# A change to a kernel

A Trainium2 kernel in raw Bass. Each change is traced through the code before it is run; then its result is given, and at the end why.

## The inputs

From the reference program:

~~~python
kernel_name = 'mk_gnn_preln_d1_gnn_r8_89997f'
_drawn_inputs = setup_inputs
def setup_inputs(seed: int=0):
    np.random.seed(seed)
    _w = jnp.asarray
    def _rec_inputs():
        import jax
        import jax.numpy as jnp
        _gk = jax.random.key(seed)
        x = -0.0009044 + 1 * jax.random.normal(jax.random.fold_in(_gk, 1), (12500, 32), jnp.float32)
        _s = jax.random.randint(jax.random.fold_in(_gk, 2), (200000,), 0, 12500, jnp.int32)
        _d = jax.random.randint(jax.random.fold_in(_gk, 3), (200000,), 0, 12500, jnp.int32)
        _loop = jnp.arange(12500, dtype=jnp.int32)
        src = jnp.concatenate([_s, _d, _loop])
        dst = jnp.concatenate([_d, _s, _loop])
        _o = jnp.argsort(dst, stable=True)
        src = src[_o]
        dst = dst[_o]
        edge_attr_32 = 0.000196303 + 1.00016 * jax.random.normal(jax.random.fold_in(_gk, 11), (412500, 32), jnp.float32)
        return (x, src, dst, edge_attr_32)
    x, src, dst, edge_attr_32 = _rec_inputs()
    def _L0_gnn_setup():
        import jax, jax.numpy as jnp
        import numpy as np
        N_NODES = 6250
        N_EDGES = 100000
        X_DIM = 32
        E_DIM = 32
        HID = 64
        OUT = 32
        key = jax.random.key(seed)
        ks = jax.random.split(key, 6)
        x = jax.random.normal(ks[0], (N_NODES, X_DIM), dtype=jnp.float32)
        edge_index = jax.random.randint(ks[1], (2, N_EDGES), 0, N_NODES, dtype=jnp.int64)
        edge_attr = jax.random.normal(ks[2], (N_EDGES, E_DIM), dtype=jnp.float32)
        in_dim = 2 * X_DIM + E_DIM
        W1 = jax.random.normal(ks[3], (in_dim, HID), dtype=jnp.float32) * (1.0 / np.sqrt(in_dim))
        b1 = jnp.zeros((HID,), dtype=jnp.float32)
        W2 = jax.random.normal(ks[4], (HID, OUT), dtype=jnp.float32) * (1.0 / np.sqrt(HID))
        b2 = jnp.zeros((OUT,), dtype=jnp.float32)
        return {'x': x, 'edge_index': edge_index, 'edge_attr': edge_attr, 'W1': W1, 'b1': b1, 'W2': W2, 'b2': b2}
    _L0_gnn_all = _L0_gnn_setup()
    _L0_gnn_in = {k: v for k, v in _L0_gnn_all.items() if k in ('W1', 'b1', 'W2', 'b2')}
    del _L0_gnn_all
    return {'x': x, 'src': src, 'dst': dst, 'edge_attr_32': edge_attr_32, 'L0_gnn_W1': _L0_gnn_in['W1'], 'L0_gnn_b1': _L0_gnn_in['b1'], 'L0_gnn_W2': _L0_gnn_in['W2'], 'L0_gnn_b2': _L0_gnn_in['b2']}
def setup_inputs(seed=0):
    import zlib
    import numpy as np
    out = dict(_drawn_inputs(seed))
    spreads = {'L0_gnn_b1': (0.0, 0.1), 'L0_gnn_b2': (0.0, 0.1)}
    factors = {}
    for name, (base, spread) in spreads.items():
        noise = np.random.default_rng([zlib.crc32(name.encode()), seed]).standard_normal(out[name].shape)
        drawn = base * np.exp(spread * noise) if base else spread * noise
        out[name] = jnp.asarray(drawn.astype(out[name].dtype))
    for name, factor in factors.items():
        out[name] = (out[name] * factor).astype(out[name].dtype)
    return out
~~~

## The kernel

This version passes the check below. Parts that the changes do not touch are left out, as marked.

~~~python
from contextlib import ExitStack
import concourse.bass as bass
from concourse import mybir
F32 = mybir.dt.float32
F32R = mybir.dt.float32r
F16 = mybir.dt.float16
BF16 = mybir.dt.bfloat16
I32 = mybir.dt.int32
U32 = mybir.dt.uint32
ALU = mybir.AluOpType
ACT = mybir.ActivationFunctionType
AX = mybir.AxisListType
P = 128
Q = 4
COLS = 8
CE = P * COLS
RING = 8
PRE = 3
LAG = 2
AHEAD = 4
MIX = P
GROUP = 8
KEYS = 4
WIN = 64
ANY = P * Q
OUT_PART = 28
EPS = 1e-5
def gnn_layer(nc, x, src, dst, edge_attr, W1, b1, W2, b2, out):
    N, D = x.shape
    E = src.shape[0]
    HID = W1.shape[1]
    C = -(-E // CE)
    LAST = E - CE
    T = -(-N // P)
    TAIL = N - (T - 1) * P
    TG = -(-T // Q)
    NB = -(-C // P)
    NP_ROWS = T * P + WIN
    BATCHES = (C - PRE) // 2
    CLASSES = -(-T // GROUP)
    ONE_TILE = T - GROUP * (CLASSES - 1) <= Q
    assert ONE_TILE
    assert D == 32 and HID == 64 and W2.shape[1] == D and (C - PRE) % RING == 0
    FULLP = N // T
    REST = N - FULLP * T
    assert FULLP < P
    h_dram = nc.dram_tensor("h_rows", (N, D), F32, kind="Internal").ap()
    term_dram = nc.dram_tensor("term_rows", (NP_ROWS, HID), F32, kind="Internal").ap()
    loc_dram = nc.dram_tensor("loc_rows", (C, CE), BF16, kind="Internal").ap()
    keep_dram = nc.dram_tensor("keep_rows", (C, CE), BF16, kind="Internal").ap()
    end_dram = nc.dram_tensor("end_rows", (C, CE), BF16, kind="Internal").ap()
    key_dram = nc.dram_tensor("key_rows", (PRE + 2 * BATCHES + 2, 2 * MIX), F16, kind="Internal").ap()
    def rows_of(b):
        return min(P, C - b * P)
    ctx = ExitStack()
    with ctx:
        def sb(name, shape, dt=F32):
            return ctx.enter_context(nc.sbuf_tensor(name, shape, dt))
        def pb(name, shape=(P, 4 * P)):
            return ctx.enter_context(nc.psum_tensor(name, list(shape), F32))
        def sem(name):
            return ctx.enter_context(nc.semaphore(name))
        best = sb("best", [P, NP_ROWS])
        h_win = sb("h_win", [P, Q * TG, D])
        hot = sb("hot", [P, CLASSES, 2 * MIX], F32R)
        table = [sb(f"table{n}", [P, Q * TG, D], F32R) for n in range(2)]
        masked = sb("masked", [P, 2, 2 * MIX])
        key_ring = sb("key_ring", [P, KEYS, 2, 2, MIX], F16)
        firsts = sb("firsts", [1, C], I32)
        feat = sb("feat", [P, RING, COLS, 2 * D])
# ... lines 71 to 82 left out
        zeros = sb("zeros", [WIN, HID])
# ... lines 84 to 90 left out
        w1_rep = sb("w1_rep", [P, HID])
# ... lines 92 to 101 left out
        any_dst_h = sb("any_dst_h", [P, Q, P])
# ... lines 103 to 111 left out
        at = T * HID
# ... lines 113 to 117 left out
            "p (a e) -> p a e", a=2) for n in range(2))
        keep_stage = keep_ring[:].rearrange("p (a q) e -> p a q e", a=2)
        key_part = [z.bitcast(I32).rearrange("p (b e) -> p b e", b=NB)
                    for z in (any_dst_h[:].rearrange("p b c -> p (b c)"), masked[:].rearrange("p t e -> p (t e)"))]
        key_stage = key_ring[:].rearrange("p k c a e -> p (k c a e)")[:, 0:NB * 2 * MIX].rearrange(
            "p (b a e) -> p b a e", b=NB, a=2)
        cent = best[:, 0:T * D].rearrange("p (t d) -> p t d", d=D)
# ... lines 125 to 133 left out
        ps_hid = pb("ps_hid")
# ... lines 135 to 149 left out
        PIECES = [(0, FULLP // 16 * 16), (FULLP // 16 * 16, FULLP)]
# ... lines 151 to 160 left out
        S = {n: sem(n) for n in s_names.split()}
# ... lines 162 to 174 left out
        NPART = FULLP + 1
        part = Q * -(-TG // 4)
        h_parts = [(a, min(a + part, T)) for a in range(0, T, part)]
        out_parts = [(a, min(a + OUT_PART, T)) for a in range(0, T, OUT_PART)]
        PER_HALF = [16 * (sum(z > a for a, z in PIECES) + (REST > t0)) for t0, _ in halves]
        EVEN = sum(PER_HALF)
        attr = edge_attr.rearrange("e f -> (e f)")
        NBD = 4 + 2 + 2 + 3 * Q
        AUX = 16 * 5
        def known(s):
            return isinstance(s, int)
        def later(i, n):
            return not known(i) or n > 0
        def steps(eng, step, after={}):
            for v in range(PRE):
                step(0, v)
                if v in after:
                    after[v]()
            with eng.Fori(0, (C - PRE) // RING) as i:
                for u in range(RING):
                    step(i, PRE + u)
        def got(slot, turn):
            per = 16 * (COLS - 1)
            return 16 * COLS + turn * per if slot < PRE else turn * per + per
        def any_steps(eng, any_step):
            with eng.Fori(0, E // ANY) as c:
                any_step(c, c * ANY)
            any_step(E // ANY, E - ANY)
# ... lines 203 to 213 left out
        def win_dmas(dma, dram, tile, to_dram, t0, t1, done):
            full = min(t1, T - 1)
            d = dram[t0 * P:full * P, :].rearrange("(t p) d -> p t d", p=P)
            s_ = tile[:, t0:full, :]
            (dma(d, s_) if to_dram else dma(s_, d)).then_inc(done, 16)
            if t1 == T:
                d = dram[(T - 1) * P:N, :]
                s_ = tile[0:TAIL, T - 1, :]
                (dma(d, s_) if to_dram else dma(s_, d)).then_inc(done, 16)
        def node_terms(eng, copy, par):
            groups = list(range(par, TG, 2))
            def take_turned(n):
                eng.wait_ge(s_ht_turned[par], n + 1)
                if n >= 2:
                    eng.wait_ge(s_term_made[par], n - 1)
                copy(turned_h[par][:, n % 2, :], ps_made[par][:, 0:P]).then_inc(s_ht_out[par], 1)
            take_turned(0)
            for n, g in enumerate(groups):
                if n + 1 < len(groups):
                    take_turned(n + 1)
                eng.wait_ge(s_term_made[par], n + 1)
                z = min(Q * g + Q, T)
                copy(term_stage[:, Q * g:z, :],
                     ps_made[par][:, 2 * P:4 * P].rearrange("p (t k) -> p t k", t=Q)[:, 0:z - Q * g, :]
                     ).then_inc(s_term_out[par], 1)
        block = ctx.enter_context(nc.Block())
        @block.sync
        def _(sp):
# ... lines 242 to 245 left out
            def load_idx(at, slot):
                sp.dma_start(idx_ring[:, slot, :].rearrange("p (b q) -> p b q", b=2),
                             src[at:at + CE].rearrange("(b p q) -> p b q", b=2, q=Q)
                             if known(at) else src[bass.ds(at, CE)].rearrange("(b p q) -> p b q", b=2, q=Q)
                             ).then_inc(s_idx[slot], 16)
            def load_key(row, slot):
                sp.dma_start(key_ring[:, slot, :, :, :].rearrange("p c a e -> p (c a e)"),
                             key_dram[bass.ds(row, 2), :].rearrange("(o c) e -> o (c e)", o=1)
                             .broadcast_to([P, 4 * MIX])).then_inc(s_key[slot], 16)
            def load_aux(s, slot):
                first = sp.value_load(firsts[0:1, bass.ds(s, 1)], min_val=0, max_val=N - 1)
                sp.dma_start(loc_ring[:, slot, :],
                             loc_dram[bass.ds(s, 1), :].rearrange("a (r e) -> (a r) e", r=2).unsqueeze(1)
                             .broadcast_to([2, WIN, ANY])).then_inc(s_aux[slot], 16)
                for b in range(2):
                    sp.dma_start(term_ring[HID * b:HID * b + HID, slot, HID * b:HID * b + HID],
                                 term_dram[bass.ds(first, WIN), :]).then_inc(s_aux[slot], 16)
                sp.dma_start(keep_ring[:, slot, :],
                             keep_dram[bass.ds(s, 1), :].rearrange("a (q c) -> (a q) c", q=Q).unsqueeze(1)
                             .broadcast_to([Q, D, 2 * P])).then_inc(s_aux[slot], 16)
                sp.dma_start(end_ring[:, slot, :], end_dram[bass.ds(s, 1), :].rearrange("a (p k) -> (a p) k", p=P)
                             ).then_inc(s_aux[slot], 16)
# ... lines 268 to 295 left out
            for b in range(NB):
# ... lines 297 to 301 left out
                sp.dma_start(end_dram[b * P:b * P + r, :], end_stage[0:r, b % 2, :]).then_inc(s_staged_out[b % 2], 16)
                sp.wait_ge(S["loc_staged"], b + 1)
                sp.dma_start(loc_dram[b * P:b * P + r, :], loc_stage[0:r, b % 2, :]).then_inc(s_staged_out[b % 2], 16)
            sp.wait_ge(S["key_staged"], 1)
            for b in range(NB):
                r = rows_of(b)
                sp.dma_start(key_dram[b * P:b * P + r, :], key_stage[0:r, b, :, :].rearrange("r a e -> r (a e)")
                             ).then_inc(S["key_stored"], 16)
            sp.wait_ge(S["zeros_ready"], 1)
            sp.dma_start(key_dram[C:C + 2, :].rearrange("c (p k) -> (c p) k", k=32), zeros[0:16, 0:16].bitcast(F16)
                         ).then_inc(S["key_stored"], 16)
            sp.dma_start(term_dram[T * P:NP_ROWS, :], zeros[:]).then_inc(S["term_stored"], 16)
            for a, z in h_parts:
                groups = -(-z // Q)
                sp.wait_ge(s_term_out[0], (groups + 1) // 2)
                sp.wait_ge(s_term_out[1], groups // 2)
                sp.dma_start(term_dram[a * P:z * P, :].rearrange("(t p) k -> p t k", p=P),
                             term_stage[:, a:z, :]).then_inc(S["term_stored"], 16)
            sp.wait_ge(S["key_stored"], 16 * (NB + 1))
            for m in range(KEYS):
                load_key(PRE + 2 * m, m)
            sp.wait_ge(S["firsts_in"], 32)
            sp.wait_ge(S["blocks_ready"], 3)
            for n in range(2):
                sp.wait_ge(s_staged_out[n], 48 * ((NB + 1 - n) // 2))
            sp.wait_ge(S["term_stored"], 16 * (1 + len(h_parts)))
            for s in range(RING - LAG):
                load_aux(s, s)
            def step(s, slot, at):
                sp.wait_ge(S["feat_turned"], s - (RING - 1))
                load_idx(at, slot)
                if not known(s) or s - LAG >= RING:
                    sp.wait_ge(S["pick_ready"], s - (LAG + RING - 1))
                load_aux(s - LAG, (slot - LAG) % RING)
            def next_key(i, n):
                sp.wait_ge(S["mask_done"], i * 8 + 2 * (n - KEYS + 2))
                load_key(i * 8 + (PRE + 2 * n), n % KEYS)
            ahead = RING + 4
            turns = (C - 1 - ahead) // RING
            for s in range(RING, ahead):
# ... lines 342 to 353 left out
                sp.wait_ge(S["pick_ready"], s - (RING - 1))
                load_aux(s, s % RING)
            next_key(0, BATCHES)
            sp.wait_ge(S["feat_turned"], C)
            win_dmas(sp.dma_start, x, x_win, False, 0, T, S["x_win_in"])
            sp.wait_ge(S["best_done"], C)
            sp.wait_ge(S["flag_ready"], 1)
            with sp.If(sp.value_load(flag[0:1, 0:1], min_val=0, max_val=1)):
                def any_step(c, at):
                    sp.wait_ge(S["any_done"], c + 1)
                    sp.dma_start(feat[:, 0, 0:Q, D:2 * D],
                                 attr[bass.ds(at * D, ANY * D)].rearrange("(p q k) -> p q k", p=P, q=Q)
                                 ).then_inc(S["any_in"], 16)
                    for n, vec in enumerate((src, dst)):
                        sp.dma_start(any_idx[:, n, :], vec[bass.ds(at, ANY)].rearrange("(p q) -> p q", q=Q)
                                     ).then_inc(S["any_in"], 16)
                    sp.dma_start(any_dst, dst[bass.ds(at, ANY)].rearrange("(a e) -> a e", a=1)
                                 ).then_inc(S["any_in"], 16)
# ... lines 372 to 377 left out
        def _(pool):
# ... lines 379 to 398 left out
            def step(i, v):
                slot = v % RING
                pool.wait_ge(s_idx[slot], (i + v // RING) * 16 + 16)
                pool.sem_inc(S["chunk_begun"], 1)
                for k in range(COLS):
                    if k != Q - 1 or (known(i) and v < PRE):
                        nc.gpsimd.indirect_dma_start(
                            feat[:, slot, k, 0:D], None, h_dram,
                            bass.IndirectOffsetOnAxis(ap=idx_ring[:, slot, k:k + 1].bitcast(U32), axis=0),
                        ).then_inc(s_gather[slot], 16)
            steps(pool, step)
            pool.wait_ge(S["flag_ready"], 1)
            with pool.If(pool.value_load(flag[0:1, 0:1], min_val=0, max_val=1)):
                def any_step(c, at):
                    pool.wait_ge(S["any_in"], c * 64 + 64)
                    pool.sem_inc(S["any_gather_begun"], 1)
                    for q in range(Q):
                        for n, to in enumerate((feat[:, 0, q, 0:D], any_dst_h[:, 0, D * q:D * q + D])):
                            nc.gpsimd.indirect_dma_start(
                                to, None, h_dram,
                                bass.IndirectOffsetOnAxis(ap=any_idx[:, n, q:q + 1].bitcast(U32), axis=0),
                            ).then_inc(s_any_gather[q], 16)
                any_steps(pool, any_step)
        @block.tensor
        def _(pe):
# ... lines 424 to 444 left out
            def turn_features(i, v):
                slot, turn = v % RING, i + v // RING
                pe.wait_ge(s_gather[slot], got(slot, turn))
                pe.wait_ge(S["attr_set"], i * RING + v + 1)
                if later(i, v):
                    pe.wait_ge(S["feat_t_ready"], i * RING + v)
                for c in range(4):
                    to = 2 * P * (c % 2) + P * (c // 2)
                    mm = pe.transpose(ps_feat[:, to:to + P],
                                      feat[:, slot, 2 * c:2 * c + 2, :].rearrange("p a k -> p (a k)"), ident[:])
                mm.then_inc(S["feat_turned"], 1)
            def first_layer(i, v):
                slot, two = v % RING, v % 2
                pe.wait_ge(S["feat_t_ready"], i * RING + v + 1)
                if later(i, v):
                    pe.wait_ge(S["hid_ready"], i * RING + v)
                pe.matmul(ps_hid[:], w1_blk[:], feat_t[:, two, :], start=True, stop=False, skip_group_check=True)
                if not known(i) or v >= PRE:
                    m, part = i * 4 + (v - PRE) // 2, (v - PRE) % 2
                    pe.wait_ge(S["mask_done"], m * 2 + 4)
                    for t in range(2):
                        pe.matmul(ps_hid[HID:P, 2 * P:3 * P], w1_rep[:], masked[:, t, MIX * part:MIX * part + MIX],
                                  start=False, stop=False, skip_group_check=True)
                pe.wait_ge(S["edge_hot_ready"], i * RING + v + 1)
                pe.wait_ge(s_aux[slot], (i + v // RING) * AUX + AUX)
                pe.matmul(ps_hid[:], term_ring[:, slot, :], edge_hot[:, two, :, :].rearrange("p b c -> p (b c)"),
                          start=False, stop=True, skip_group_check=True).then_inc(S["hid_sum"], 1)
            def second_layer(i, v):
                two = v % 2
                pe.wait_ge(S["hid_ready"], i * RING + v + 1)
                if later(i, v):
                    pe.wait_ge(S["val_ready"], i * RING + v)
                for r in range(2):
                    mm = pe.matmul(val_sums[HID * r:HID * r + HID, :], w2_blk[:],
                                   hidden[:, two, r, :, :].rearrange("p b n -> p (b n)"), start=True, stop=True,
                                   skip_group_check=True)
                mm.then_inc(S["val_sum"], 1)
            def turn_ends(i, v):
                two = v % 2
                pe.wait_ge(S["run_ready"], i * RING + v + 1)
                if later(i, v):
                    pe.wait_ge(S["ends_split"], i * RING + v)
                for b in range(2):
                    mm = pe.transpose(ps_ends[:, P * b:P * b + P], running[:, two, b, :], ident[:])
                mm.then_inc(S["ends_turned"], 1)
            def pick_ends(i, v):
                two = v % 2
                pe.wait_ge(S["ends_split"], i * RING + v + 1)
                pe.wait_ge(S["end_hot_ready"], i * RING + v + 1)
                if later(i, v):
                    pe.wait_ge(S["best_done"], i * RING + v)
                for b in range(2):
                    for half in range(2):
                        mm = pe.matmul(ps_pick, ends[half][:, two, b, :],
                                       end_hot[:, two, Q * b:Q * b + Q, :].rearrange("p q n -> p (q n)"),
                                       start=(b == 0 and half == 0), stop=(b == 1 and half == 1))
                mm.then_inc(S["pick_ready"], 1)
            def select(m, classes):
                for c in classes:
                    if c == 0:
                        pe.wait_ge(S["mask_done"], m * 2 + 2)
                    pe.wait_ge(S["hot_ready"], m * CLASSES + (c + 1))
                    for t in range(1 if c == CLASSES - 1 else 2):
                        last = CLASSES - 1 if t == 0 else CLASSES - 2
                        for half in range(2):
                            at = GROUP * c + Q * t
                            mm = pe.matmul(row_sums[t], table[half][:, at:at + Q, :].rearrange("p t d -> p (t d)"),
                                           hot[:, c, :], start=(c == 0 and t == 0 and half == 0),
                                           stop=(c == last and half == 1), skip_group_check=True)
                    mm.then_inc(S["hot_used"], 1)
            GAPS = (((0, 1), (2,), (3, 4), (5,), (6,)), ((7, 8), (9, 10), (11, 12), (), ()))
            def step(i, v):
                if not known(i) or v == PRE - 1:
                    gaps = GAPS[(v - PRE + 1) % 2]
                    m = i * 4 + (v - PRE + 1) // 2
                else:
                    gaps = ((),) * 5
                    m = 0
                if later(i, v):
                    first_layer(i, v - 1)
                select(m, gaps[0])
                if later(i, v - 1):
                    turn_ends(i, v - 2)
                select(m, gaps[1])
                turn_features(i, v)
                select(m, gaps[2])
                if later(i, v):
                    second_layer(i, v - 1)
                select(m, gaps[3])
                if later(i, v - 1):
                    pick_ends(i, v - 2)
                select(m, gaps[4])
            def turn_worst():
                pe.wait_ge(S["worst_ready"], 1)
                pe.transpose(ps_flag[0:1, :], worst[:], ident[:]).then_inc(S["flag_turned"], 1)
            for par in range(2):
                pe.wait_ge(s_term_out[par], (TG + 1 - par) // 2)
            def begin_mixed():
                turn_worst()
                pe.wait_ge(S["low_ready"], 1)
                pe.wait_ge(S["flag_ready"], 1)
            def clear_mixed():
                pe.wait_ge(S["cols_cleared"], RING)
            steps(pe, step, {1: begin_mixed, PRE - 1: clear_mixed})
            first_layer(0, C - 1)
            turn_ends(0, C - 2)
            second_layer(0, C - 1)
            pick_ends(0, C - 2)
            turn_ends(0, C - 1)
            pick_ends(0, C - 1)
            pe.wait_ge(S["flag_ready"], 1)
            with pe.If(pe.value_load(flag[0:1, 0:1], min_val=0, max_val=1)):
                def any_step(c, at):
                    for q in range(Q):
                        pe.wait_ge(s_any_gather[q], c * 32 + 32)
                    for k in range(2):
                        pe.transpose(ps_feat[:, P * k:P * k + P],
                                     feat[:, 0, 2 * k:2 * k + 2, :].rearrange("p a k -> p (a k)"), ident[:])
                    pe.transpose(ps_ends[:, 0:P], any_dst_h[:, 0, :], ident[:]).then_inc(S["any_turned"], 1)
                    pe.wait_ge(S["any_t_ready"], c * 2 + 2)
                    for k in range(2):
                        pe.matmul(ps_hid[:, P * k:P * k + P], w1_blk[:], feat_t[:, 0, P * k:P * k + P],
                                  start=True, stop=False, skip_group_check=True)
                        mm = pe.matmul(ps_hid[:, P * k:P * k + P],
                                       w1_dst[:, 2 * k:2 * k + 2, :].rearrange("p t k -> p (t k)"), running[:, 0, 0, :],
                                       start=False, stop=True, skip_group_check=True)
                    mm.then_inc(S["any_hid_sum"], 1)
                    pe.wait_ge(S["any_hid_ready"], c + 1)
                    for k in range(2):
                        mm = pe.matmul(val_sums[HID * k:HID * k + HID, 0:P], w2_blk[:],
                                       hidden[:, 0, 0, k, :], start=True, stop=True, skip_group_check=True)
                    mm.then_inc(S["any_val_sum"], 1)
# ... lines 577 to 587 left out
        def _(act):
            def load_attr(at, part):
                act.dma_start(attr_ring[:, part, :].rearrange("p (b n) -> p b n", b=2),
                              attr[bass.ds(at * D, CE * D)].rearrange("(b p n) -> p b n", b=2, p=P)
                              ).then_inc(s_attr[part], 16)
# ... lines 593 to 624 left out
            def rectify(i, v):
                act.wait_ge(S["hid_sum"], i * RING + v + 1)
                nc.scalar.activation(hidden[:, v % 2, :, :, :].rearrange("p r b n -> p (r b n)"), ps_hid[:], ACT.Relu,
                                     bias=b1_col[:, 0:1]).then_inc(S["hid_ready"], 1)
            def take_ends(i, v):
                act.wait_ge(S["ends_turned"], i * RING + v + 1)
                nc.scalar.copy(ends[0][:, v % 2, :, :], ps_ends.rearrange("p (b c) -> p b c", b=2)
                               ).then_inc(S["ends_ready"], 1)
            def take_features(i, v, at):
                act.wait_ge(S["feat_turned"], i * RING + v + 1)
                nc.scalar.copy(feat_t[:, v % 2, :], ps_feat[:]).then_inc(S["feat_t_ready"], 1)
                if not known(i) or v + RING < C:
                    set_attr(i, v + RING)
                if at is not None:
                    act.wait_ge(S["attr_set"], i * RING + v + RING + 1)
                    load_attr(at, v % AHEAD)
            def add_bias(i, v):
                act.wait_ge(S["val_sum"], i * RING + v + 1)
                if later(i, v):
                    act.wait_ge(S["run_ready"], i * RING + v)
                nc.scalar.activation(biased, val_sums, ACT.Identity, bias=b2_col[:, 0:1]).then_inc(S["val_ready"], 1)
            def step(i, v, at):
                if later(i, v):
                    rectify(i, v - 1)
                if later(i, v - 1):
                    take_ends(i, v - 2)
                take_features(i, v, at)
                if later(i, v):
                    add_bias(i, v - 1)
            act.wait_ge(S["w_in"], 16 * NBD)
            def at_of(s):
                n = s + RING + AHEAD
                return n * CE if n < C - 1 else LAST if n == C - 1 else None
# ... lines 658 to 665 left out
            for v in range(lead + RING * turns, C):
                step(0, v, at_of(v))
            rectify(0, C - 1)
            take_ends(0, C - 2)
            add_bias(0, C - 1)
            take_ends(0, C - 1)
            act.wait_ge(S["flag_ready"], 1)
            with act.If(act.value_load(flag[0:1, 0:1], min_val=0, max_val=1)):
                def any_step(c, at):
                    act.wait_ge(S["any_turned"], c + 1)
                    nc.scalar.copy(feat_t[:, 0, 0:2 * P], ps_feat[:, 0:2 * P]).then_inc(S["any_t_ready"], 1)
                    nc.scalar.copy(running[:, 0, 0, :], ps_ends[:, 0:P]).then_inc(S["any_t_ready"], 1)
                    act.wait_ge(S["any_hid_sum"], c + 1)
                    nc.scalar.activation(hidden[:, 0, 0, :, :].rearrange("p b n -> p (b n)"), ps_hid[:, 0:2 * P],
                                         ACT.Relu, bias=b1_col[:, 0:1]).then_inc(S["any_hid_ready"], 1)
                    act.wait_ge(S["any_val_sum"], c + 1)
                    nc.scalar.activation(running[:, 1, 0, :], val_sums[:, 0:P], ACT.Identity,
                                         bias=b2_col[:, 0:1]).then_inc(S["any_val_ready"], 1)
                any_steps(act, any_step)
        @block.vector
        def _(dve):
# ... lines 687 to 722 left out
                                               in1=rstd[0:NPART, a:z].unsqueeze(2).broadcast_to([NPART, z - a, D]),
                                               op0=ALU.max, op1=ALU.mult).then_inc(S["h_even_done"], 1)
            nc.vector.memset(h_win[:, T - 1:Q * TG, :], 0.0).then_inc(S["pads"], 1)
            for slot in range(PRE, RING):
                nc.vector.memset(feat[:, slot, Q - 1, 0:D], 0.0).then_inc(S["cols_cleared"], 1)
            dve.wait_ge(S["dst_in"], 16 * (NB + 1))
            nc.vector.tensor_copy(base[:, 0, :], dst_rows[:, :, 0]).then_inc(S["base_step"], 1)
            dve.wait_ge(S["base_step"], 1)
# ... lines 731 to 787 left out
                                    ALU.bitwise_and).then_inc(S["key_step"], 1)
            dve.wait_ge(S["key_step"], 4)
            nc.vector.tensor_copy(key_stage[:, :, 1, :], high).then_inc(S["key_staged"], 1)
            for t in range(2):
                nc.vector.memset(masked[:, t, :], 0.0).then_inc(S["mask_done"], 1)
            dve.wait_ge(S["const_ready"], 5)
            nc.vector.tensor_copy(class_at[:], class_i[:])
            for k in range(Q):
# ... lines 796 to 799 left out
            for k in range(COLS):
                nc.vector.tensor_copy(iota_view[:, k, :], iota_i[:])
            nc.vector.engine_nop().then_inc(S["const_ready"], 1)
            node_terms(dve, nc.vector.tensor_copy, 1)
            dve.wait_ge(S["high_ready"], 1)
            nc.vector.tensor_tensor(table[1][:], h_win[:], table[0][:].bitcast(F32), ALU.subtract).then_inc(S["low_ready"], 1)
            def build_hot(i, n, classes):
                dve.wait_ge(s_key[n % KEYS], i * 16 + (n // KEYS * 16 + 16))
                for c in classes:
                    if later(i, n):
                        dve.wait_ge(S["hot_used"], i * (4 * CLASSES) + ((n - 1) * CLASSES + c + 1))
                    nc.vector.tensor_scalar(hot[:, c, :].rearrange("p (c e) -> p c e", c=2),
                                            key_ring[:, n % KEYS, :, 0, :], class_at[:, c:c + 1], None,
                                            ALU.is_equal).then_inc(S["hot_ready"], 1)
            def mask_rows(i, n):
                dve.wait_ge(S["hot_used"], i * (4 * CLASSES) + (n * CLASSES + CLASSES))
                for t in range(2):
                    nc.vector.scalar_tensor_tensor(
                        out=masked[:, t, :].rearrange("p (c e) -> p c e", c=2), in0=key_ring[:, n % KEYS, :, 1, :],
                        scalar=group_at[:, t:t + 1], in1=row_sums[t].rearrange("p (c e) -> p c e", c=2),
                        op0=ALU.is_equal, op1=ALU.mult).then_inc(S["mask_done"], 1)
            def scan(i, v):
                dve.wait_ge(S["val_ready"], i * RING + v + 1)
                nc.vector.tensor_tensor_scan(running[:, v % 2, :, :].rearrange("p b c -> p (b c)"),
                                             keep_ring[:, v % RING, :], biased, 0.0, ALU.mult,
                                             ALU.max).then_inc(S["run_ready"], 1)
            def place_edges(i, v):
                dve.wait_ge(s_aux[v % RING], (i + v // RING) * AUX + AUX)
                if later(i, v - 1):
                    dve.wait_ge(S["hid_sum"], i * RING + v - 1)
                nc.vector.tensor_scalar(edge_hot[:, v % 2, :, :].rearrange("p b c -> p (b c)"),
                                        loc_ring[:, v % RING, :], place[:, 0:1], None,
                                        ALU.is_equal).then_inc(S["edge_hot_ready"], 1)
            def place_ends(i, v):
                if later(i, v - 1):
                    dve.wait_ge(S["pick_ready"], i * RING + v - 1)
                nc.vector.tensor_tensor(end_hot[:, v % 2, :, :], iota_view,
                                        end_ring[:, v % RING, :].unsqueeze(2).broadcast_to([P, COLS, WIN]),
                                        ALU.is_equal).then_inc(S["end_hot_ready"], 1)
            def split_ends(i, v):
                dve.wait_ge(S["ends_ready"], i * RING + v + 1)
                nc.vector.tensor_tensor(ends[1][:, v % 2, :, :], ps_ends.rearrange("p (b c) -> p b c", b=2),
                                        ends[0][:, v % 2, :, :].bitcast(F32), ALU.subtract
                                        ).then_inc(S["ends_split"], 1)
            def keep_best(i, v):
                at = dve.value_load(firsts[0:1, bass.ds(i * RING + v, 1)], min_val=0, max_val=N - 1)
                dve.wait_ge(S["pick_ready"], i * RING + v + 1)
                if later(i, v):
                    dve.wait_ge(S["best_done"], i * RING + v)
                else:
                    dve.wait_ge(S["best_zero"], 1)
                for q in range(Q):
                    col = best[D * q:D * q + D, bass.ds(at, WIN)]
                    mm = nc.vector.tensor_tensor(col, ps_pick[D * q:D * q + D, WIN * q:WIN * q + WIN], col, ALU.max)
                mm.then_inc(S["best_done"], 1)
            EARLY, LATE = range(0, 7), range(7, CLASSES)
            def step(i, v):
                if later(i, v - 1):
                    scan(i, v - 2)
                place_edges(i, v)
                if not known(i):
                    if (v - PRE) % 2 == 0:
                        build_hot(i, (v - PRE) // 2 + 1, EARLY)
                        split_ends(i, v - 2)
                        mask_rows(i, (v - PRE) // 2)
                    else:
                        build_hot(i, (v - PRE) // 2 + 1, LATE)
                        split_ends(i, v - 2)
                elif v:
                    build_hot(i, 0, (EARLY, LATE)[v - 1])
                    if v > 1:
                        split_ends(i, v - 2)
                if later(i, v):
                    place_ends(i, v - 1)
                if later(i, v - 1):
                    keep_best(i, v - 2)
                if known(i):
                    dve.wait_ge(S["feat_turned"], v + 1)
                    nc.vector.memset(feat[:, v, Q - 1, 0:D], 0.0).then_inc(S["cols_cleared"], 1)
                if known(i) and v == 1:
                    dve.wait_ge(S["term_stored"], 16 * (1 + len(h_parts)))
                    nc.vector.memset(best[:], 0.0).then_inc(S["best_zero"], 1)
            def check():
                dve.wait_ge(S["flag_turned"], 1)
                nc.vector.tensor_reduce(flag_f[:], ps_flag[0:1, :], AX.X, ALU.max).then_inc(S["check_step"], 1)
                dve.wait_ge(S["check_step"], 7)
                nc.vector.tensor_scalar(flag[:], flag_f[:], 0.0, None, ALU.is_gt).then_inc(S["flag_ready"], 1)
            dve.wait_ge(S["const_ready"], 6)
            dve.wait_ge(S["firsts_in"], 32)
            steps(dve, step, {1: check})
            scan(0, C - 2)
            place_ends(0, C - 1)
            split_ends(0, C - 2)
            keep_best(0, C - 2)
            scan(0, C - 1)
            split_ends(0, C - 1)
            keep_best(0, C - 1)
            dve.wait_ge(S["best_done"], C)
            dve.wait_ge(S["flag_ready"], 1)
            with dve.If(dve.value_load(flag[0:1, 0:1], min_val=0, max_val=1)):
                nc.vector.memset(best[:], 0.0).then_inc(S["any_zero"], 1)
                dve.wait_ge(S["any_zero"], 1)
                dve.sem_inc(S["any_done"], 1)
                def any_step(c, at_):
                    dve.wait_ge(S["any_in"], c * 64 + 64)
                    dve.wait_ge(S["any_val_ready"], c + 1)
                    dve.sem_inc(S["any_begun"], 1)
                    with dve.Fori(0, P) as p:
                        for q in range(Q):
                            at = dve.value_load(any_dst[0:1, bass.ds(p * Q + q, 1)], min_val=0, max_val=N - 1)
                            col = best[D * q:D * q + D, bass.ds(at, 1)]
                            nc.vector.tensor_tensor(col, col, running[D * q:D * q + D, 1, 0, bass.ds(p, 1)], ALU.max)
                        dve.drain()
                    dve.sem_inc(S["any_done"], 1)
# ... lines 914 to 935 left out
_OUT = "out_dram"
def kernel(x, src, dst, edge_attr_32, L0_gnn_W1, L0_gnn_b1, L0_gnn_W2, L0_gnn_b2):
# ... lines 938 to 944 left out
    for name, a in given.items():
        a = np.ascontiguousarray(a)
        arrays[name + "_in"] = a
        aps[name] = nc.dram_tensor(name + "_in", a.shape, mybir.dt.from_np(a.dtype), kind="ExternalInput").ap()
    aps["out"] = nc.dram_tensor(_OUT, arrays["x_in"].shape, F32, kind="ExternalOutput").ap()
# ... lines 950 to 953 left out
~~~

## The check

Each version is built for the chip and then run in the instruction-level simulator with its race detector on. The run must end, and the outputs must be finite and agree with the reference within bounds. A version can fail by a data race, a semaphore race, a deadlock, NaN or inf, wrong values, a read of memory that it has not written, or a refusal by the build. The simulator fills memory that was never written with NaN and refuses most reads of bytes that still belong to an earlier tile.

## Change 1, to the kernel above

~~~diff
--- before.py
+++ after.py
@@ -15,8 +15,9 @@
 COLS = 8
 CE = P * COLS
 RING = 8
-PRE = 3
-LAG = 2
+FULL = 3
+PRE = 11
+LAG = 4
 AHEAD = 4
 MIX = P
 GROUP = 8
@@ -36,11 +37,11 @@
     TG = -(-T // Q)
     NB = -(-C // P)
     NP_ROWS = T * P + WIN
-    BATCHES = (C - PRE) // 2
+    BATCHES = (C - FULL) // 2
     CLASSES = -(-T // GROUP)
     ONE_TILE = T - GROUP * (CLASSES - 1) <= Q
     assert ONE_TILE
-    assert D == 32 and HID == 64 and W2.shape[1] == D and (C - PRE) % RING == 0
+    assert D == 32 and HID == 64 and W2.shape[1] == D and (C - PRE) % RING == 0 and (C - FULL) % 2 == 0
     FULLP = N // T
     REST = N - FULLP * T
     assert FULLP < P
@@ -49,7 +50,7 @@
     loc_dram = nc.dram_tensor("loc_rows", (C, CE), BF16, kind="Internal").ap()
     keep_dram = nc.dram_tensor("keep_rows", (C, CE), BF16, kind="Internal").ap()
     end_dram = nc.dram_tensor("end_rows", (C, CE), BF16, kind="Internal").ap()
-    key_dram = nc.dram_tensor("key_rows", (PRE + 2 * BATCHES + 2, 2 * MIX), F16, kind="Internal").ap()
+    key_dram = nc.dram_tensor("key_rows", (FULL + 2 * BATCHES + 4, 2 * MIX), F16, kind="Internal").ap()
     def rows_of(b):
         return min(P, C - b * P)
     ctx = ExitStack()
@@ -64,7 +65,7 @@
         h_win = sb("h_win", [P, Q * TG, D])
         hot = sb("hot", [P, CLASSES, 2 * MIX], F32R)
         table = [sb(f"table{n}", [P, Q * TG, D], F32R) for n in range(2)]
-        masked = sb("masked", [P, 2, 2 * MIX])
+        masked = sb("masked", [P, 2, 2, 2 * MIX])
         key_ring = sb("key_ring", [P, KEYS, 2, 2, MIX], F16)
         firsts = sb("firsts", [1, C], I32)
         feat = sb("feat", [P, RING, COLS, 2 * D])
@@ -118,7 +119,7 @@
             "p (a e) -> p a e", a=2) for n in range(2))
         keep_stage = keep_ring[:].rearrange("p (a q) e -> p a q e", a=2)
         key_part = [z.bitcast(I32).rearrange("p (b e) -> p b e", b=NB)
-                    for z in (any_dst_h[:].rearrange("p b c -> p (b c)"), masked[:].rearrange("p t e -> p (t e)"))]
+                    for z in (any_dst_h[:].rearrange("p b c -> p (b c)"), masked[:, 0, :, :].rearrange("p t e -> p (t e)"))]
         key_stage = key_ring[:].rearrange("p k c a e -> p (k c a e)")[:, 0:NB * 2 * MIX].rearrange(
             "p (b a e) -> p b a e", b=NB, a=2)
         cent = best[:, 0:T * D].rearrange("p (t d) -> p t d", d=D)
@@ -195,7 +196,7 @@
                     step(i, PRE + u)
         def got(slot, turn):
             per = 16 * (COLS - 1)
-            return 16 * COLS + turn * per if slot < PRE else turn * per + per
+            return 16 * COLS + turn * per if slot < FULL else turn * per + per
         def any_steps(eng, any_step):
             with eng.Fori(0, E // ANY) as c:
                 any_step(c, c * ANY)
@@ -308,7 +309,7 @@
                 sp.dma_start(key_dram[b * P:b * P + r, :], key_stage[0:r, b, :, :].rearrange("r a e -> r (a e)")
                              ).then_inc(S["key_stored"], 16)
             sp.wait_ge(S["zeros_ready"], 1)
-            sp.dma_start(key_dram[C:C + 2, :].rearrange("c (p k) -> (c p) k", k=32), zeros[0:16, 0:16].bitcast(F16)
+            sp.dma_start(key_dram[C:C + 4, :].rearrange("c (p k) -> (c p) k", k=32), zeros[0:32, 0:16].bitcast(F16)
                          ).then_inc(S["key_stored"], 16)
             sp.dma_start(term_dram[T * P:NP_ROWS, :], zeros[:]).then_inc(S["term_stored"], 16)
             for a, z in h_parts:
@@ -319,7 +320,7 @@
                              term_stage[:, a:z, :]).then_inc(S["term_stored"], 16)
             sp.wait_ge(S["key_stored"], 16 * (NB + 1))
             for m in range(KEYS):
-                load_key(PRE + 2 * m, m)
+                load_key(FULL + 2 * m, m)
             sp.wait_ge(S["firsts_in"], 32)
             sp.wait_ge(S["blocks_ready"], 3)
             for n in range(2):
@@ -335,7 +336,7 @@
                 load_aux(s - LAG, (slot - LAG) % RING)
             def next_key(i, n):
                 sp.wait_ge(S["mask_done"], i * 8 + 2 * (n - KEYS + 2))
-                load_key(i * 8 + (PRE + 2 * n), n % KEYS)
+                load_key(i * 8 + (FULL + 2 * n), n % KEYS)
             ahead = RING + 4
             turns = (C - 1 - ahead) // RING
             for s in range(RING, ahead):
@@ -354,6 +355,7 @@
                 sp.wait_ge(S["pick_ready"], s - (RING - 1))
                 load_aux(s, s % RING)
             next_key(0, BATCHES)
+            next_key(0, BATCHES + 1)
             sp.wait_ge(S["feat_turned"], C)
             win_dmas(sp.dma_start, x, x_win, False, 0, T, S["x_win_in"])
             sp.wait_ge(S["best_done"], C)
@@ -401,7 +403,7 @@
                 pool.wait_ge(s_idx[slot], (i + v // RING) * 16 + 16)
                 pool.sem_inc(S["chunk_begun"], 1)
                 for k in range(COLS):
-                    if k != Q - 1 or (known(i) and v < PRE):
+                    if k != Q - 1 or (known(i) and v < FULL):
                         nc.gpsimd.indirect_dma_start(
                             feat[:, slot, k, 0:D], None, h_dram,
                             bass.IndirectOffsetOnAxis(ap=idx_ring[:, slot, k:k + 1].bitcast(U32), axis=0),
@@ -459,11 +461,11 @@
                 if later(i, v):
                     pe.wait_ge(S["hid_ready"], i * RING + v)
                 pe.matmul(ps_hid[:], w1_blk[:], feat_t[:, two, :], start=True, stop=False, skip_group_check=True)
-                if not known(i) or v >= PRE:
-                    m, part = i * 4 + (v - PRE) // 2, (v - PRE) % 2
-                    pe.wait_ge(S["mask_done"], m * 2 + 4)
+                if v >= FULL:
+                    m, part = i * 4 + (v - FULL) // 2, (v - FULL) % 2
+                    pe.wait_ge(S["mask_done"], m * 2 + 2)
                     for t in range(2):
-                        pe.matmul(ps_hid[HID:P, 2 * P:3 * P], w1_rep[:], masked[:, t, MIX * part:MIX * part + MIX],
+                        pe.matmul(ps_hid[HID:P, 2 * P:3 * P], w1_rep[:], masked[:, (v - FULL) // 2 % 2, t, MIX * part:MIX * part + MIX],
                                   start=False, stop=False, skip_group_check=True)
                 pe.wait_ge(S["edge_hot_ready"], i * RING + v + 1)
                 pe.wait_ge(s_aux[slot], (i + v // RING) * AUX + AUX)
@@ -501,8 +503,8 @@
                 mm.then_inc(S["pick_ready"], 1)
             def select(m, classes):
                 for c in classes:
-                    if c == 0:
-                        pe.wait_ge(S["mask_done"], m * 2 + 2)
+                    if c == 0 and not (known(m) and m == 0):
+                        pe.wait_ge(S["mask_done"], m * 2)
                     pe.wait_ge(S["hot_ready"], m * CLASSES + (c + 1))
                     for t in range(1 if c == CLASSES - 1 else 2):
                         last = CLASSES - 1 if t == 0 else CLASSES - 2
@@ -512,27 +514,23 @@
                                            hot[:, c, :], start=(c == 0 and t == 0 and half == 0),
                                            stop=(c == last and half == 1), skip_group_check=True)
                     mm.then_inc(S["hot_used"], 1)
-            GAPS = (((0, 1), (2,), (3, 4), (5,), (6,)), ((7, 8), (9, 10), (11, 12), (), ()))
+            GAPS = (((6, 7), (8, 9), (10, 11), (12,), ()), ((), (), (0, 1), (2, 3), (4, 5)))
             def step(i, v):
-                if not known(i) or v == PRE - 1:
-                    gaps = GAPS[(v - PRE + 1) % 2]
-                    m = i * 4 + (v - PRE + 1) // 2
-                else:
-                    gaps = ((),) * 5
-                    m = 0
-                if later(i, v):
+                m = i * 4 + (v - 1) // 2
+                gaps = GAPS[v % 2] if v else ((),) * 5
+                turn_features(i, v)
+                select(m, gaps[0])
+                if v >= 1:
                     first_layer(i, v - 1)
-                select(m, gaps[0])
-                if later(i, v - 1):
-                    turn_ends(i, v - 2)
                 select(m, gaps[1])
-                turn_features(i, v)
+                if v >= 2:
+                    second_layer(i, v - 2)
                 select(m, gaps[2])
-                if later(i, v):
-                    second_layer(i, v - 1)
+                if v >= 3:
+                    turn_ends(i, v - 3)
                 select(m, gaps[3])
-                if later(i, v - 1):
-                    pick_ends(i, v - 2)
+                if v >= 4:
+                    pick_ends(i, v - 4)
                 select(m, gaps[4])
             def turn_worst():
                 pe.wait_ge(S["worst_ready"], 1)
@@ -545,12 +543,16 @@
                 pe.wait_ge(S["flag_ready"], 1)
             def clear_mixed():
                 pe.wait_ge(S["cols_cleared"], RING)
-            steps(pe, step, {1: begin_mixed, PRE - 1: clear_mixed})
+            steps(pe, step, {0: begin_mixed, RING - 1: clear_mixed})
             first_layer(0, C - 1)
+            second_layer(0, C - 2)
+            turn_ends(0, C - 3)
+            pick_ends(0, C - 4)
+            second_layer(0, C - 1)
             turn_ends(0, C - 2)
-            second_layer(0, C - 1)
+            pick_ends(0, C - 3)
+            turn_ends(0, C - 1)
             pick_ends(0, C - 2)
-            turn_ends(0, C - 1)
             pick_ends(0, C - 1)
             pe.wait_ge(S["flag_ready"], 1)
             with pe.If(pe.value_load(flag[0:1, 0:1], min_val=0, max_val=1)):
@@ -644,13 +646,13 @@
                     act.wait_ge(S["run_ready"], i * RING + v)
                 nc.scalar.activation(biased, val_sums, ACT.Identity, bias=b2_col[:, 0:1]).then_inc(S["val_ready"], 1)
             def step(i, v, at):
+                take_features(i, v, at)
                 if later(i, v):
                     rectify(i, v - 1)
                 if later(i, v - 1):
-                    take_ends(i, v - 2)
-                take_features(i, v, at)
-                if later(i, v):
-                    add_bias(i, v - 1)
+                    add_bias(i, v - 2)
+                if later(i, v - 2):
+                    take_ends(i, v - 3)
             act.wait_ge(S["w_in"], 16 * NBD)
             def at_of(s):
                 n = s + RING + AHEAD
@@ -666,8 +668,10 @@
             for v in range(lead + RING * turns, C):
                 step(0, v, at_of(v))
             rectify(0, C - 1)
+            add_bias(0, C - 2)
+            take_ends(0, C - 3)
+            add_bias(0, C - 1)
             take_ends(0, C - 2)
-            add_bias(0, C - 1)
             take_ends(0, C - 1)
             act.wait_ge(S["flag_ready"], 1)
             with act.If(act.value_load(flag[0:1, 0:1], min_val=0, max_val=1)):
@@ -723,7 +727,7 @@
                                                in1=rstd[0:NPART, a:z].unsqueeze(2).broadcast_to([NPART, z - a, D]),
                                                op0=ALU.max, op1=ALU.mult).then_inc(S["h_even_done"], 1)
             nc.vector.memset(h_win[:, T - 1:Q * TG, :], 0.0).then_inc(S["pads"], 1)
-            for slot in range(PRE, RING):
+            for slot in range(FULL, RING):
                 nc.vector.memset(feat[:, slot, Q - 1, 0:D], 0.0).then_inc(S["cols_cleared"], 1)
             dve.wait_ge(S["dst_in"], 16 * (NB + 1))
             nc.vector.tensor_copy(base[:, 0, :], dst_rows[:, :, 0]).then_inc(S["base_step"], 1)
@@ -788,8 +792,6 @@
                                     ALU.bitwise_and).then_inc(S["key_step"], 1)
             dve.wait_ge(S["key_step"], 4)
             nc.vector.tensor_copy(key_stage[:, :, 1, :], high).then_inc(S["key_staged"], 1)
-            for t in range(2):
-                nc.vector.memset(masked[:, t, :], 0.0).then_inc(S["mask_done"], 1)
             dve.wait_ge(S["const_ready"], 5)
             nc.vector.tensor_copy(class_at[:], class_i[:])
             for k in range(Q):
@@ -800,6 +802,8 @@
             for k in range(COLS):
                 nc.vector.tensor_copy(iota_view[:, k, :], iota_i[:])
             nc.vector.engine_nop().then_inc(S["const_ready"], 1)
+            dve.wait_ge(S["loc_staged"], NB)
+            nc.vector.memset(best[:, T * HID:NP_ROWS], 0.0).then_inc(S["best_zero"], 1)
             node_terms(dve, nc.vector.tensor_copy, 1)
             dve.wait_ge(S["high_ready"], 1)
             nc.vector.tensor_tensor(table[1][:], h_win[:], table[0][:].bitcast(F32), ALU.subtract).then_inc(S["low_ready"], 1)
@@ -815,7 +819,7 @@
                 dve.wait_ge(S["hot_used"], i * (4 * CLASSES) + (n * CLASSES + CLASSES))
                 for t in range(2):
                     nc.vector.scalar_tensor_tensor(
-                        out=masked[:, t, :].rearrange("p (c e) -> p c e", c=2), in0=key_ring[:, n % KEYS, :, 1, :],
+                        out=masked[:, n % 2, t, :].rearrange("p (c e) -> p c e", c=2), in0=key_ring[:, n % KEYS, :, 1, :],
                         scalar=group_at[:, t:t + 1], in1=row_sums[t].rearrange("p (c e) -> p c e", c=2),
                         op0=ALU.is_equal, op1=ALU.mult).then_inc(S["mask_done"], 1)
             def scan(i, v):
@@ -847,38 +851,30 @@
                 if later(i, v):
                     dve.wait_ge(S["best_done"], i * RING + v)
                 else:
-                    dve.wait_ge(S["best_zero"], 1)
+                    dve.wait_ge(S["best_zero"], 2)
                 for q in range(Q):
                     col = best[D * q:D * q + D, bass.ds(at, WIN)]
                     mm = nc.vector.tensor_tensor(col, ps_pick[D * q:D * q + D, WIN * q:WIN * q + WIN], col, ALU.max)
                 mm.then_inc(S["best_done"], 1)
-            EARLY, LATE = range(0, 7), range(7, CLASSES)
+            EARLY, LATE = range(0, 6), range(6, CLASSES)
             def step(i, v):
-                if later(i, v - 1):
+                place_edges(i, v)
+                if v % 2 == 0:
+                    build_hot(i, v // 2, EARLY)
+                else:
+                    build_hot(i, v // 2, LATE)
+                if v >= 2:
                     scan(i, v - 2)
-                place_edges(i, v)
-                if not known(i):
-                    if (v - PRE) % 2 == 0:
-                        build_hot(i, (v - PRE) // 2 + 1, EARLY)
-                        split_ends(i, v - 2)
-                        mask_rows(i, (v - PRE) // 2)
-                    else:
-                        build_hot(i, (v - PRE) // 2 + 1, LATE)
-                        split_ends(i, v - 2)
-                elif v:
-                    build_hot(i, 0, (EARLY, LATE)[v - 1])
-                    if v > 1:
-                        split_ends(i, v - 2)
-                if later(i, v):
-                    place_ends(i, v - 1)
-                if later(i, v - 1):
-                    keep_best(i, v - 2)
-                if known(i):
+                if v >= 2 and v % 2 == 0:
+                    mask_rows(i, v // 2 - 1)
+                if v >= 3:
+                    split_ends(i, v - 3)
+                    place_ends(i, v - 3)
+                if v >= 4:
+                    keep_best(i, v - 4)
+                if known(i) and v < FULL:
                     dve.wait_ge(S["feat_turned"], v + 1)
                     nc.vector.memset(feat[:, v, Q - 1, 0:D], 0.0).then_inc(S["cols_cleared"], 1)
-                if known(i) and v == 1:
-                    dve.wait_ge(S["term_stored"], 16 * (1 + len(h_parts)))
-                    nc.vector.memset(best[:], 0.0).then_inc(S["best_zero"], 1)
             def check():
                 dve.wait_ge(S["flag_turned"], 1)
                 nc.vector.tensor_reduce(flag_f[:], ps_flag[0:1, :], AX.X, ALU.max).then_inc(S["check_step"], 1)
@@ -886,13 +882,20 @@
                 nc.vector.tensor_scalar(flag[:], flag_f[:], 0.0, None, ALU.is_gt).then_inc(S["flag_ready"], 1)
             dve.wait_ge(S["const_ready"], 6)
             dve.wait_ge(S["firsts_in"], 32)
-            steps(dve, step, {1: check})
+            dve.wait_ge(S["term_stored"], 16 * (1 + len(h_parts)))
+            nc.vector.memset(best[:, 0:T * HID], 0.0).then_inc(S["best_zero"], 1)
+            steps(dve, step, {0: check})
             scan(0, C - 2)
+            split_ends(0, C - 3)
+            place_ends(0, C - 3)
+            keep_best(0, C - 4)
+            scan(0, C - 1)
+            split_ends(0, C - 2)
+            place_ends(0, C - 2)
+            keep_best(0, C - 3)
+            split_ends(0, C - 1)
             place_ends(0, C - 1)
-            split_ends(0, C - 2)
             keep_best(0, C - 2)
-            scan(0, C - 1)
-            split_ends(0, C - 1)
             keep_best(0, C - 1)
             dve.wait_ge(S["best_done"], C)
             dve.wait_ge(S["flag_ready"], 1)
~~~

### Trace

1. The hunks in order:
   - Constants: `FULL=3`, `PRE=11`, `LAG=4`. `BATCHES`, the assert and the rows of `key_dram` follow them.
   - `masked` gains a parity dimension, and `key_part` takes `masked[:, 0]`.
   - `got` and the pool condition use `FULL`. Four zero key rows are stored, and `next_key(0, BATCHES+1)` is added.
   - `first_layer` and `select` have new `mask_done` thresholds. `GAPS`, the PE step and its epilogue are reordered.
   - `clear_mixed` moves to after step 7 and `begin_mixed` to after step 0.
   - The ACT step is reordered.
   - DVE: the masked memsets are removed. `best` is cleared in two parts, the upper one early. The step and epilogue are reordered, and `best_zero` becomes 2.

2. Shapes. C = 403, and C-PRE = 392 = 49*8. C-FULL = 400, so BATCHES = 200. T = 98, TG = 25, CLASSES = 13, NB = 4, NP_ROWS = 12608. `key_dram` has 407 rows, and rows 403..406 are zeroed: 4*256 halves = 32 rows of 32, which `zeros[0:32, 0:16].bitcast(F16)` supplies. Batch 201 reads rows 405 and 406, inside the tensor. `masked` grows by 2 KiB; the SBUF total cannot be formed.

3. Gather counts. Slot 0 at v=8 has turn 1, so `got` = 128+112 = 240. The pool posts 8 gathers at v=0 and 7 at v=8, which is 240. Slot 3 at v=11, i=0: 112+112 = 224, also matched. In the last trip, i=48 and v=18 give chunk 402.

4. Do the mask and key counts fit without the two initial increments? `mask_rows(n)` now leaves 2n+2. Chunk 3 uses batch 0 and waits for 2. `select(m)` at class 0 waits for 2m, which is batch m-1 masked. `next_key(n)` waits for 2n-4, so batch n-3 is masked, stricter than the needed n-4. That count arrives in DVE step 2n-4, before key n is needed at step 2n. For batch 201 the wait is 398, batch 198, reached at step 398. The loop placements of `next_key` are among lines left out; the counts themselves fit.

5. Is `masked[n%2]` overwritten too early? Batch n-2 serves chunks 2n-1 and 2n. `mask_rows(n)` waits for class 12 of batch n, issued in PE step 2n+2, while `first_layer(2n)` is in step 2n+1. The Trainium skill states that matmuls complete in program order, so the reads are finished.

6. The PE/DVE cycle at a middle step w=20:
   - PE turns 20, selects classes 6,7 of batch 9 (DVE step 19), and runs first layer 19 (edges from DVE 19, mask batch 8 from DVE step 18).
   - Second layer 18 lets ACT bias it, after `scan(17)` of DVE 19. DVE then does `scan(18)`.
   - `turn_ends(17)` needs `scan(17)` and `split_ends(16)`, both in DVE 19. Class 12 then frees `mask_rows(9)`.
   - `take_ends(17)` frees `split_ends(17)`. `pick_ends(16)` needs only DVE 19 work and frees `keep_best(16)`.

   At w=21, classes 0..5 of batch 10 come from DVE step 20. At w=402, `build_hot(201, EARLY)` waits for batch 200 uses from PE step 401. No cycle appears.

7. Double buffers.
   - `feat_t[v%2]`: `turn_features(v)` follows `first_layer(v-2)`.
   - `hidden`: `first_layer(v)` follows `second_layer(v-2)`.
   - `running`: `scan(v)` needs `second_layer(v)` in PE step v+2, after `turn_ends(v-2)` in step v+1.
   - `ends[0]`: `turn_ends(v)` in step v+3 follows `pick_ends(v-2)` in step v+2.
   - `end_hot`: `place_ends(v)` waits for pick v-2.

   In the epilogue `turn_ends(C-1)` follows `pick_ends(C-3)`, so the same distances hold.

8. Aux loading. SP step 12 waits `pick_ready` 1 and reloads slot 0 for chunk 8; pick 0 follows all uses of that slot. Tail chunk 402 waits for 395, pick 394 in PE step 398. Chunks 399..401 are loaded by the same tail. No starvation is seen.

9. Cleared columns. PE steps 3..7 no longer follow `wait_ge(S["cols_cleared"], RING)`. `begin_mixed` after step 0 waits for `low_ready` and `flag_ready`, both on DVE instructions after the memsets of slots 3..7; the DVE queue is FIFO. Slots 0..2 are read again only from step 8, after `clear_mixed`. This holds as long as a later DVE increment stands for earlier writes, which the kernel's `engine_nop` increment also assumes.

10. ACT loop. Its `lead` is defined in lines left out. `take_ends(i, v-3)` needs `lead` of at least 3, which the printed lines neither show nor contradict.

11. Lower part of `best`. `memset(best[:, 0:T*HID])` waits `term_stored` for all parts, so the DMAs out of `term_stage` have completed. The words 0..6271 are safe.

12. Upper part: is anything still reading words 6272..12607? Line `at = T * HID` starts a layout just past the term stage, followed by a pair of views ending `"p (a e) -> p a e", a=2) for n in range(2))`. `keep_stage` is taken from `keep_ring` separately. The remaining two-slot stages, indexed `[0:r, b % 2, :]`, are `end_stage` and `loc_stage`, and each fits that pair. Their base is in a line left out, but the offset and the new wait on staging both point to `best`.

13. Following those views: SP does `wait_ge(S["loc_staged"], b + 1)` and then starts the DMA from `loc_stage`, with `.then_inc(s_staged_out[b % 2], 16)`. The new DVE code is `wait_ge(S["loc_staged"], NB)` and then the memset. Count 4 both releases SP's DMA of block 3 and releases the memset. Completion of the DMA is told by `s_staged_out`, whose final 96 per slot is awaited by SP much later. A reuse wait for slot b%2 would cover blocks 0 and 1 only.

14. Could another edge close it? In the old code the whole memset came in DVE step 1, after `place_edges` waited `s_aux[0]`; SP loads aux only after `s_staged_out` is full, so that chain ordered the DMA reads. The new upper memset stands before `node_terms` and before any `s_aux` wait. The printed waits just before it, `key_step` and `const_ready`, say nothing of SP's DMA. The Trainium skill on DMA makes the full completion count the sign that a transfer is done. The read of blocks 2 and 3 and the memset are therefore unordered.

15. Weighing: the pipeline reorder traces clean. The fault met first is the early upper memset against the staging DMAs out of the same words, present on every schedule if the views lie in `best`. The hidden view base and ACT `lead` leave some doubt. The forecast is a data race.

Verdict before the run: it fails with a data race (chance of passing: 30 in 100).

### Result

The version passed the check.

## Why change 1 passed

A near version deadlocked:

~~~text
DeadlockException: Deadlock detected!
simulate(): machine quiescent with 7 timeline(s) still parked — deadlock:
  The program has branches, so an instruction said to be still to come may never run.
  Core 0: DVE is stuck at I-5050 (RegisterAlu, just before kernel.py:814): key_in1 (Sem201) is 800 and must be >= 816. Everything found on this core that adds to it has run; SP I-698 (DMACopy, kernel.py:253) is the last in program order.
[cut]
~~~

From that version to this one:

~~~diff
--- before.py
+++ after.py
@@ -51,5 +51,5 @@
     keep_dram = nc.dram_tensor("keep_rows", (C, CE), BF16, kind="Internal").ap()
     end_dram = nc.dram_tensor("end_rows", (C, CE), BF16, kind="Internal").ap()
-    key_dram = nc.dram_tensor("key_rows", (FULL + 2 * BATCHES + 2, 2 * MIX), F16, kind="Internal").ap()
+    key_dram = nc.dram_tensor("key_rows", (FULL + 2 * BATCHES + 4, 2 * MIX), F16, kind="Internal").ap()
     def rows_of(b):
         return min(P, C - b * P)
@@ -310,5 +310,5 @@
                              ).then_inc(S["key_stored"], 16)
             sp.wait_ge(S["zeros_ready"], 1)
-            sp.dma_start(key_dram[C:C + 2, :].rearrange("c (p k) -> (c p) k", k=32), zeros[0:16, 0:16].bitcast(F16)
+            sp.dma_start(key_dram[C:C + 4, :].rearrange("c (p k) -> (c p) k", k=32), zeros[0:32, 0:16].bitcast(F16)
                          ).then_inc(S["key_stored"], 16)
             sp.dma_start(term_dram[T * P:NP_ROWS, :], zeros[:]).then_inc(S["term_stored"], 16)
@@ -356,4 +356,5 @@
                 load_aux(s, s % RING)
             next_key(0, BATCHES)
+            next_key(0, BATCHES + 1)
             sp.wait_ge(S["feat_turned"], C)
             win_dmas(sp.dma_start, x, x_win, False, 0, T, S["x_win_in"])
~~~

The easiest place to break is the key that is read ahead. The new DVE step calls `build_hot(i, v // 2, EARLY)` on every even step. The last chunk, 402, is i = 48, v = 18, so it asks for batch 48*4 + 9 = 201, in slot 201 % 4 = 1. Its wait is 48*16 + (9//4*16 + 16) = 816.

Slot 1 is loaded for batches 1, 5, ..., 201, which is 51 loads and 816. The near version had no `next_key(0, BATCHES + 1)`, so 50 loads left 800. That is the message: `key_in1` "is 800 and must be >= 816". The rule comes from the code: each batch that is waited for needs its own load posted.

The added load waits for `mask_done` 398, which `mask_rows(198)` leaves at DVE step 398, so it closes no cycle. It reads rows 3 + 402 = 405 and 406. With `+ 2` the tensor had 405 rows, 0 to 404; with `+ 4` it has 407. The `key_dram[C:C + 4, :]` store fills rows 403 to 406 before the first load, through `key_stored` 16*(NB+1). The load without these rows was not run. The PE selects only up to batch 200, so the hot rows of batch 201 feed nothing.

On a chip. No chip run of this version is shown, and a pass in the simulator leaves that open.

The trace in hindsight. Step 12 went wrong, and steps 13 to 15 rest on it. It placed `end_stage` and `loc_stage` in the upper part of `best` because `at = T * HID` precedes a pair of views, although the names of that pair are not printed. The two-slot shape proves nothing: `keep_stage = keep_ring[:].rearrange("p (a q) e -> p a q e", a=2)` has it too and lies in a ring.

The printed code pointed elsewhere. `sp.wait_ge(s_staged_out[n], 48 * ((NB + 1 - n) // 2))` stands just before the first `load_aux`, which writes `loc_ring`, `keep_ring` and `end_ring`. Its 48 per block counts three stores for each block before any of these rings is overwritten. `keep_stage` is printed as part of `keep_ring`. A slot of `loc_ring` takes `ANY` = 512 elements, so its 8 slots have room for two stages of 2 * 1024; `end_ring`, at 8 elements a slot, is too small for `end_stage`. The bases of the other two stages are not printed, so it is only likely that the early clear of `best` touches none of them. The pass shows no such race.

Steps 2, 4 and 6 got the rows, the wait of 398 and `build_hot(201, EARLY)` right, but no step counted slot 1's loads against 816.

To carry over. When a loop is shifted so that it builds one batch further ahead, compute the last batch index it asks for, then count that ring slot's loads against its last wait and the source rows against the tensor. Do not place a buffer in another tensor unless a printed line says so.
